# A change to a kernel

A Trainium2 kernel in Tile for eight cores. Each change is traced through the code before it is run; then its result is given, and at the end why.

## The reference

~~~python
import numpy as np
import jax
import jax.numpy as jnp
def _softmax(x, axis=-1):
    return jax.nn.softmax(x, axis=axis)
def _gelu(x):
    return jax.nn.gelu(x, approximate=True)
def _silu(x):
    return jax.nn.silu(x)
def _sigmoid(x):
    return jax.nn.sigmoid(x)
def _layernorm(x, axis=-1, eps=1e-05):
    m = jnp.mean(x, axis=axis, keepdims=True)
    v = jnp.var(x, axis=axis, keepdims=True)
    return (x - m) / jnp.sqrt(v + eps)
def _scatter_add(tgt, idx, src, axis=0):
    return tgt.at[idx].add(src)
def _segment_sum(src, seg, n):
    return jax.ops.segment_sum(src, seg, n)
kernel_name = 'mk_metaformer_d1_conv_nhwc768_r2_ca2980'
def setup_float32(seed: int=0):
    np.random.seed(seed)
    _w = jnp.asarray
    def _rec_inputs():
        import jax
        import jax.numpy as jnp
        _gk = jax.random.key(0)
        x = -0.0008768 + 1.001 * jax.random.normal(jax.random.fold_in(_gk, 1), (1, 48, 48, 384), jnp.float32)
        return x
    x = _rec_inputs()
    def _L0_conv_setup():
        import jax, jax.numpy as jnp
        import numpy as np
        NUM_HEADS = 12
        def _rel_gather(rel_pos, size):
            coords = jnp.arange(size)[:, None] - jnp.arange(size)[None, :] + (size - 1)
            return rel_pos[coords]
        key = jax.random.key(0)
        ks = jax.random.split(key, 7)
        B, H, W, C = (1, 48, 48, 384)
        hd = C // NUM_HEADS
        s = 0.02
        return {'x': jax.random.normal(ks[0], (B, H, W, C), jnp.float32), 'qkv_w': jax.random.normal(ks[1], (C, 3 * C), jnp.float32) * s, 'qkv_b': jax.random.normal(ks[2], (3 * C,), jnp.float32) * s, 'proj_w': jax.random.normal(ks[3], (C, C), jnp.float32) * s, 'proj_b': jax.random.normal(ks[4], (C,), jnp.float32) * s, 'rel_pos_h': jax.random.normal(ks[5], (2 * H - 1, hd), jnp.float32) * s, 'rel_pos_w': jax.random.normal(ks[6], (2 * W - 1, hd), jnp.float32) * s}
    _L0_conv_all = _L0_conv_setup()
    _L0_conv_in = {k: v for k, v in _L0_conv_all.items() if k in ('qkv_w', 'qkv_b', 'proj_w', 'proj_b', 'rel_pos_h', 'rel_pos_w')}
    del _L0_conv_all
    def _L0_ffn_setup():
        import jax, jax.numpy as jnp
        import numpy as np
        B, T, D = (4, 1024, 384)
        E, F, K = (8, 4 * 384, 2)
        key = jax.random.key(0)
        ks = jax.random.split(key, 5)
        s = 0.02
        return {'x': jax.random.normal(ks[0], (B, T, D), dtype=jnp.float32), 'Wg': jax.random.normal(ks[1], (D, E), dtype=jnp.float32) * s, 'bg': jnp.zeros((E,), dtype=jnp.float32), 'W1': jax.random.normal(ks[2], (E, D, F), dtype=jnp.float32) * s, 'b1': jnp.zeros((E, F), dtype=jnp.float32), 'W2': jax.random.normal(ks[3], (E, F, D), dtype=jnp.float32) * s, 'b2': jnp.zeros((E, D), dtype=jnp.float32)}
    _L0_ffn_all = _L0_ffn_setup()
    _L0_ffn_in = {k: v for k, v in _L0_ffn_all.items() if k in ('Wg', 'bg', 'W1', 'b1', 'W2', 'b2')}
    del _L0_ffn_all
    return {'x': x, 'L0_conv_qkv_w': _L0_conv_in['qkv_w'], 'L0_conv_qkv_b': _L0_conv_in['qkv_b'], 'L0_conv_proj_w': _L0_conv_in['proj_w'], 'L0_conv_proj_b': _L0_conv_in['proj_b'], 'L0_conv_rel_pos_h': _L0_conv_in['rel_pos_h'], 'L0_conv_rel_pos_w': _L0_conv_in['rel_pos_w'], 'L0_ffn_Wg': _L0_ffn_in['Wg'], 'L0_ffn_bg': _L0_ffn_in['bg'], 'L0_ffn_W1': _L0_ffn_in['W1'], 'L0_ffn_b1': _L0_ffn_in['b1'], 'L0_ffn_W2': _L0_ffn_in['W2'], 'L0_ffn_b2': _L0_ffn_in['b2']}
def reference_float32(x, L0_conv_qkv_w, L0_conv_qkv_b, L0_conv_proj_w, L0_conv_proj_b, L0_conv_rel_pos_h, L0_conv_rel_pos_w, L0_ffn_Wg, L0_ffn_bg, L0_ffn_W1, L0_ffn_b1, L0_ffn_W2, L0_ffn_b2):
    import jax
    import jax.numpy as jnp
    def _L0_conv_ref(x, qkv_w, qkv_b, proj_w, proj_b, rel_pos_h, rel_pos_w):
        import jax, jax.numpy as jnp
        import numpy as np
        NUM_HEADS = 12
        def _rel_gather(rel_pos, size):
            coords = jnp.arange(size)[:, None] - jnp.arange(size)[None, :] + (size - 1)
            return rel_pos[coords]
        B, H, W, C = x.shape
        nh = NUM_HEADS
        hd = C // nh
        scale = hd ** (-0.5)
        S = H * W
        qkv = x @ qkv_w + qkv_b
        qkv = qkv.reshape(B, S, 3, nh, hd).transpose(2, 0, 3, 1, 4)
        qkv = qkv.reshape(3, B * nh, S, hd)
        q, k, v = (qkv[0], qkv[1], qkv[2])
        attn = jnp.einsum('bqd,bkd->bqk', q * scale, k)
        Rh = _rel_gather(rel_pos_h, H)
        Rw = _rel_gather(rel_pos_w, W)
        qr = q.reshape(B * nh, H, W, hd)
        rel_h = jnp.einsum('bhwc,hkc->bhwk', qr, Rh)
        rel_w = jnp.einsum('bhwc,wkc->bhwk', qr, Rw)
        bias = (rel_h[..., :, None] + rel_w[..., None, :]).reshape(B * nh, S, S)
        attn = jax.nn.softmax(attn + bias, axis=-1)
        out = jnp.einsum('bqk,bkd->bqd', attn, v)
        out = out.reshape(B, nh, H, W, hd).transpose(0, 2, 3, 1, 4).reshape(B, H, W, C)
        return out @ proj_w + proj_b
    def _L0_ffn_ref(x, Wg, bg, W1, b1, W2, b2):
        import jax, jax.numpy as jnp
        import numpy as np
        B, T, D = (4, 1024, 384)
        E, F, K = (8, 4 * 384, 2)
        b, t, d = x.shape
        x_flat = x.reshape(-1, d)
        n = x_flat.shape[0]
        gates = jax.nn.softmax(x_flat @ Wg + bg, axis=-1)
        topk_g, topk_i = jax.lax.top_k(gates, K)
        combine = jnp.zeros((n, W1.shape[0]), dtype=gates.dtype)
        combine = combine.at[jnp.arange(n)[:, None], topk_i].add(topk_g)
        h = jnp.einsum('nd,edf->enf', x_flat, W1) + b1[:, None, :]
        h = jax.nn.gelu(h, approximate=False)
        y = jnp.einsum('enf,efd->end', h, W2) + b2[:, None, :]
        out = jnp.einsum('ne,end->nd', combine, y)
        return out.reshape(b, t, d)
    def _gn(v, G=32, eps=1e-05):
        B_, H_, W_, C_ = v.shape
        g = v.reshape(B_, H_, W_, G, C_ // G)
        m = jnp.mean(g, axis=(1, 2, 4), keepdims=True)
        s = jnp.var(g, axis=(1, 2, 4), keepdims=True)
        return ((g - m) / jnp.sqrt(s + eps)).reshape(v.shape)
    def _ln_c(v, eps=1e-06):
        m = jnp.mean(v, axis=-1, keepdims=True)
        s = jnp.var(v, axis=-1, keepdims=True)
        return (v - m) / jnp.sqrt(s + eps)
    def _ln_t(v, eps=1e-05):
        m = jnp.mean(v, axis=-1, keepdims=True)
        s = jnp.var(v, axis=-1, keepdims=True)
        return (v - m) / jnp.sqrt(s + eps)
    def _to_tokens(v):
        B_, H_, W_, C_ = v.shape
        return v.reshape(B_, H_ * W_, C_)
    def _from_tokens(t, like):
        return t.reshape(like.shape)
    x = x + _L0_conv_ref(_ln_c(x), L0_conv_qkv_w, L0_conv_qkv_b, L0_conv_proj_w, L0_conv_proj_b, L0_conv_rel_pos_h, L0_conv_rel_pos_w)
    t = _to_tokens(x)
    t = t + _L0_ffn_ref(_ln_t(t), L0_ffn_Wg, L0_ffn_bg, L0_ffn_W1, L0_ffn_b1, L0_ffn_W2, L0_ffn_b2)
    x = _from_tokens(t, x)
    return x
_drawn_inputs = setup_float32
def setup_float32(seed=0):
    import zlib
    import numpy as np
    out = dict(_drawn_inputs(seed))
    spreads = {'L0_ffn_bg': (0.0, 2.0), 'L0_ffn_b1': (0.0, 2.0), 'L0_ffn_b2': (0.0, 1.835)}
    factors = {'L0_conv_qkv_w': 8.0,
     'L0_conv_qkv_b': 6.826,
     'L0_conv_proj_w': 6.761,
     'L0_conv_proj_b': 19.401,
     'L0_conv_rel_pos_h': 8.0,
     'L0_conv_rel_pos_w': 8.0,
     'L0_ffn_Wg': 3.56,
     'L0_ffn_W1': 6.917,
     'L0_ffn_W2': 3.501}
    for name, (base, spread) in spreads.items():
        noise = np.random.default_rng([zlib.crc32(name.encode()), seed]).standard_normal(out[name].shape)
        drawn = base * np.exp(spread * noise) if base else spread * noise
        out[name] = jnp.asarray(drawn.astype(out[name].dtype))
    for name, factor in factors.items():
        out[name] = (out[name] * factor).astype(out[name].dtype)
    return out
def setup_inputs():
    return {k: jnp.asarray(v).astype(jnp.bfloat16) for k, v in setup_float32(0).items()}
def reference(**inputs):
    out = reference_float32(**{k: v.astype(jnp.float32) for k, v in inputs.items()})
    return jax.tree.map(lambda v: v.astype(jnp.bfloat16), out)
~~~

## The kernel

This version passes the check below. Parts that the changes do not touch are left out, as marked.

~~~python
from contextlib import ExitStack
import concourse.bass as bass
from concourse import mybir
from concourse.libnrt import PhysicalAddress, get_dma_mask_from_physical, logical_to_physical_core_id
from concourse.kernels.custom_comms.mesh import (
    tile_mesh_alltoall_device,
)
BF = mybir.dt.bfloat16
F32 = mybir.dt.float32
F16 = mybir.dt.float16
I32 = mybir.dt.int32
U32 = mybir.dt.uint32
ACTF = mybir.ActivationFunctionType
ALU = mybir.AluOpType
AX = mybir.AxisListType
GROUPS = [list(range(8))]
SCALE = 32 ** -0.5
SHIFT = 40.0
NT = 288
NSLOT = 576
HEADS = [2, 0, 1]
LMIN, LMAX = 1e-25, 1e30
def input_shard_spec():
    return {}
def kernel(tc, ins, outs):
# ... lines 26 to 36 left out
    PE, ACT, DVE, POOL = (mybir.EngineType.PE, mybir.EngineType.Activation, mybir.EngineType.DVE,
                          mybir.EngineType.Pool)
    es = ExitStack()
    with es:
# ... lines 41 to 45 left out
        stat = es_c.enter_context(tc.sbuf_pool(name="stat", bufs=3))
# ... lines 47 to 51 left out
        relw_in = pre.tile([95, 3, 32], BF, name="relw_in")
        relA_in = pre.tile([47, 3, 32], BF, name="relA_in")
        relB_in = pre.tile([47, 3, 32], BF, name="relB_in")
        nc.scalar.dma_start(out=relw_in[:], in_=rpw[:, :].unsqueeze(1).broadcast_to([95, 3, 32]))
        nc.scalar.dma_start(out=relA_in[:], in_=rph[24:71, :].unsqueeze(1).broadcast_to([47, 3, 32]))
        xt = [pre.tile([128, 3, 384], BF, name=f"xt{b}") for b in range(6)]
        wqkv = pre.tile([128, 3, 3, 96], BF, name="wqkv")
        qb = pre.tile([96, 1], BF, name="qb")
        def load_own(c):
            nc.sync.dma_start(
                out=xt[c][:], in_=x[bass.ds(hf * 1152 + c * 384, 384), :].rearrange("(b p) c -> p b c", p=128))
        def load_w(t):
            nc.sync.dma_start(
                out=wqkv[:, :, t, :],
                in_=qkv_w[:, bass.ds(g * 96 + t * 384, 96)].rearrange("(n p) f -> p n f", p=128))
# ... lines 67 to 78 left out
        wp = early.tile([96, 4, 384], BF, name="wp")
        nc.sync.dma_start(out=wp[:], in_=proj_w.rearrange("(g d) f -> d g f", d=96))
        bv = early.tile([96, 4], BF, name="bv")
        with nc.allow_non_contiguous_dma(reason="tiny"):
            nc.sync.dma_start(out=bv[:], in_=qkv_b[768:1152].rearrange("(g d) -> d g", d=96))
        pbT = early.tile([128, 3], BF, name="pbT")
        with nc.allow_non_contiguous_dma(reason="tiny"):
            nc.sync.dma_start(out=pbT[:], in_=proj_b.rearrange("(n p) -> p n", p=128))
        pb = early.tile([1, 384], BF, name="pb")
        nc.sync.dma_start(out=pb[:], in_=proj_b[:].unsqueeze(0))
        wgt = early.tile([128, 3, 8], BF, name="wgt")
        nc.sync.dma_start(out=wgt[:], in_=Wg.rearrange("(n p) e -> p n e", p=128))
        bgt = early.tile([96, 8], BF, name="bgt")
        nc.sync.dma_start(out=bgt[:], in_=bg[:].partition_broadcast(96))
        b1in = early.tile([96, 128], BF, name="b1in")
        nc.sync.dma_start(out=b1in[:], in_=b1.rearrange("e (n p) -> (e n) p", p=128))
        b2in = early.tile([24, 128], BF, name="b2in")
        nc.sync.dma_start(out=b2in[:], in_=b2.rearrange("e (n p) -> (e n) p", p=128))
        xloc = early.tile([96, 3, 384], BF, name="xloc")
# ... lines 98 to 104 left out
        def load_expert(e, pool):
            t1 = pool.tile([128, 3, 1536], BF, name=f"w1_{e}")
            nc.sync.dma_start(out=t1[:], in_=W1[e].rearrange("(n p) f -> p n f", p=128))
            t2 = pool.tile([128, 12, 384], BF, name=f"w2_{e}")
            nc.sync.dma_start(out=t2[:], in_=W2[e].rearrange("(n p) f -> p n f", p=128))
            w1t[e] = t1
            w2t[e] = t2
        for e in range(5):
            load_expert(e, wts)
        identf = const.tile([128, 128], F32, name="identf")
        ident = const.tile([128, 128], BF, name="ident")
        identh = const.tile([128, 128], F16, name="identh")
        nhalf = const.tile([128, 9], F32, name="nhalf")
        jrev = pre.tile([95, 95], BF, name="jrev")
        zer = attc.tile([128, 297], BF, name="zer")
        junk = pre.tile([128, 512], BF, name="junk")
        relT = pre.tile([96, 24, 96], BF, name="relT")
        relW = pre.tile([96, 48, 96], BF, name="relW")
        kaug = attc.tile([128, 3, 2304], F16, name="kaug")
        qaug = attc.tile([128, 3, 1152], F16, name="qaug")
        vaug = attc.tile([128, 18, 3, 33], F16, name="vaug")
        attn = attc.tile([128, 9, 96], F16, name="attn")
        half1 = attc.tile([128, 3, 9, 33], F32, name="half1")
        okt = attc.tile([128, 3, 9], F32, name="okt")
        xT = pre.tile([128, 3, 2304], F16, name="xT")
        qst = pre.tile([96, 1152], F16, name="qst")
        kst = pre.tile([96, 2304], F16, name="kst")
        ones = early.tile([128, 128], BF, name="ones")
        upper = early.tile([96, 96], BF, name="upper")
        iota576 = early.tile([96, NSLOT], F16, name="iota576")
        iota8 = early.tile([96, 8], F32, name="iota8")
        b1T = early.tile([128, 96], F32, name="b1T")
        b2T = early.tile([128, 24], F32, name="b2T")
        x2 = early.tile([96, 3, 384], F32, name="x2")
        wgc = early.tile([128, 3, 8], F32, name="wgc")
        wgh = early.tile([128, 2, 3, 8], BF, name="wgh")
        wpgf = early.tile([96, 4, 8], F32, name="wpgf")
        wpg = early.tile([96, 4, 2, 8], F16, name="wpg")
        xg = early.tile([96, 3, 8], F32, name="xg")
        recv = early.tile([128, 9, 96], F16, name="recv")
        def windows(a, n, w):
            return bass.AP(a.tensor, a.offset, [a.ap[0], [1, n], [1, w]])
        lnst = {}
        def ln_stats(c, ks=(0, 1, 2)):
            if 0 in ks:
                lnst[c] = (stat.tile([128, 3, 2], F32, name="mv"), stat.tile([128, 3, 6], F32, name="st"))
            mv, st = lnst[c]
            for k in ks:
                nc.vector.bn_stats(out=st[:, k, :], in_=xt[c][:, k, :])
            if 2 not in ks:
                return
            for k in range(3):
                nc.vector.bn_aggr(out=mv[:, k, :], in_=st[:, k, :])
            rs = stat.tile([128, 3], F32, name="rs")
            nc.vector.tensor_scalar(rs[:], mv[:, :, 1], 1e-6, None, op0=ALU.add)
            nc.gpsimd.tensor_tensor(out=rs[:], in0=rs[:], in1=nhalf[:, 0:3], op=ALU.pow)
            lnst[c] = (mv, rs)
        def ln_norm(c):
            mv, rs = lnst[c]
            xn = pre.tile([128, 3, 384], F16, name="xn", bufs=3)
            for k in range(3):
                nc.vector.tensor_scalar(xn[:, k, :], xt[c][:, k, :], mv[:, k, 0:1], rs[:, k:k + 1],
                                  op0=ALU.subtract, op1=ALU.mult)
            lnst[c] = xn
        def k_mms(ps, c):
            for n in range(3):
                nc.tensor.matmul(ps, wqkv[:, n, 1, :], xT[:, n, c * 384:(c + 1) * 384], start=n == 0, stop=n == 2)
        def v_mms(ps, c):
            for k in range(3):
                kb = 3 * c + k
                for n in range(3):
                    nc.tensor.matmul(ps[:, k, :], xT[:, n, kb * 128:(kb + 1) * 128], wqkv[:, n, 2, :], start=n == 0, stop=n == 2)
        def k_evac(ps, c):
            cs = slice(c * 384, (c + 1) * 384)
            nc.vector.tensor_scalar(kst[:, cs], ps[0:96, :], SCALE, None, op0=ALU.mult)
            for hh in HEADS:
                nc.gpsimd.tensor_copy(kaug[96:128, hh, cs], kst[32 * hh:32 * hh + 32, cs])
        def k_first(ps, c):
            nc.vector.tensor_scalar(kaug[96:128, 2, c * 384:(c + 1) * 384], ps[64:96, 0:384], SCALE, None, op0=ALU.mult)
        def k_rest(ps, c, dve=False):
            cs = slice(c * 384, (c + 1) * 384)
            if dve:
                nc.vector.tensor_scalar(kst[0:64, cs], ps[0:64, 0:384], SCALE, None, op0=ALU.mult)
            else:
                nc.scalar.activation(out=kst[0:64, cs], in_=ps[0:64, 0:384], func=ACTF.Copy, scale=SCALE)
            for hh in range(2):
                nc.gpsimd.tensor_copy(kaug[96:128, hh, cs], kst[32 * hh:32 * hh + 32, cs])
        def v_evac(ps, c):
            nc.vector.tensor_copy(vaug[:, 3 * c:3 * c + 3, :, 0:32], ps.rearrange("p k (h d) -> p k h d", h=3))
        qv = qaug[:, :, :].rearrange("p h (i w) -> p w h i", w=48)
        qs = qst[:, :].rearrange("p (i w) -> p w i", w=48)
        def relh_mms(pss, col, i0, n):
            for i in range(i0, i0 + n):
                for hh in pss:
                    r = slice(32 * hh, 32 * hh + 32)
                    nc.tensor.matmul(pss[hh][0:96, col + (i - i0) * 48:col + (i - i0 + 1) * 48], relT[r, 23 - i, :],
                                     qst[r, 48 * i:48 * i + 48], start=True, stop=True)
        def relw_mms(pss, col, w0, n):
            for w in range(w0, w0 + n):
                for hh in pss:
                    r = slice(32 * hh, 32 * hh + 32)
                    nc.tensor.matmul(pss[hh][0:96, col + (w - w0) * 24:col + (w - w0 + 1) * 24], relW[r, 47 - w, :],
                                     qs[r, w, :], start=True, stop=True)
        def relw_evac(ps, hh, w0, n):
            nc.vector.tensor_tensor(out=qv[0:96, w0:w0 + n, hh, :], in0=ps[:, 0:24 * n].rearrange("p (w i) -> p w i", i=24),
                                    in1=qv[0:96, w0:w0 + n, hh, :], op=ALU.add)
        with tc.manual_schedule(engines={PE, ACT, DVE, POOL}):
            nc.gpsimd.memset(identf[:], 1.0)
# ... lines 213 to 219 left out
            nc.gpsimd.memset(relW[:, :, 0:48], 0.0)
            nc.gpsimd.memset(vaug[:, :, :, 32:33], 1.0)
            nc.vector.memset(junk[:], 0.5)
            nc.vector.memset(zer[:], 0.0)
            nc.vector.tensor_copy(ident[:], identf[:])
            nc.vector.tensor_copy(identh[:], identf[:])
            nc.vector.tensor_tensor(
                out=kaug[0:96, 2, :].rearrange("p (a b) -> p a b", a=48),
                in0=ident[0:96, 0:48].unsqueeze(2).broadcast_to([96, 48, 48]),
                in1=ident[0:96, 48:96].unsqueeze(1).broadcast_to([96, 48, 48]), op=ALU.add)
            turn = [0]
            def bank(dt=F32, at=None):
                if at is None:
                    at = turn[0] % 7
                    turn[0] += 1
                return prep.tile([128, 512 if dt == F32 else 1024], dt, name="bk", tag=f"bk{at}")
# ... lines 236 to 238 left out
            def keep_warm(n, at=None):
                if at is not None:
                    spare = bank(at=at)
                    for _ in range(n):
                        nc.tensor.matmul(spare[:], junk[:, 0:128], junk[:], start=True, stop=True)
                    return
                for _ in range(n):
                    nc.tensor.matmul(warm[:], junk[:, 0:128], junk[:], start=True, stop=True)
            keep_warm(5)
            pr = bank(BF)
# ... lines 249 to 257 left out
            def st_tr(c):
                xn = lnst[c]
                for cb in range(3):
                    ps = bank(F16)
                    for k in range(3):
                        nc.tensor.transpose(ps[:, k * 128:(k + 1) * 128], xn[:, k, cb * 128:(cb + 1) * 128], identh[:])
                    (nc.scalar.copy if c < 2 else nc.vector.tensor_copy)(xT[:, cb, c * 384:(c + 1) * 384], ps[:, 0:384])
            def q_mm(c):
                cs = slice(c * 384, (c + 1) * 384)
                ps = bank()
                for n in range(3):
                    nc.tensor.matmul(ps[0:96, 0:384], wqkv[:, n, 0, :], xT[:, n, cs], start=n == 0, stop=n == 2)
                nc.scalar.activation(out=qst[:, cs], in_=ps[0:96, 0:384], func=ACTF.Identity, bias=qb[:, :])
                for hh in HEADS:
                    nc.gpsimd.tensor_copy(qaug[96:128, hh, cs], qst[32 * hh:32 * hh + 32, cs])
            def k_mm(c, at):
                pk = bank(at=at)
                k_mms(pk[0:96, 0:384], c)
                return pk
            ln_stats(0)
            ln_stats(1)
# ... lines 279 to 292 left out
            def rel_h(ps, hh, i0, n):
                nc.scalar.copy(qaug[0:96, hh, 48 * i0:48 * (i0 + n)], ps[0:96, 0:48 * n])
# ... lines 295 to 304 left out
            nc.gpsimd.affine_select(out=upper[:], in_=ones[0:96, 0:96], pattern=[[1, 96]], compare_op=ALU.is_gt, fill=0.0,
                                    base=0, channel_multiplier=-1)
            nc.gpsimd.iota(iota576[:], [[1, NSLOT]], base=0, channel_multiplier=0, allow_small_or_imprecise_dtypes=True)
            nc.gpsimd.iota(iota8[:], [[1, 8]], base=0, channel_multiplier=0, allow_small_or_imprecise_dtypes=True)
            rel_h(ra[2], 2, 0, 10)
            rel_h(rb[2], 2, 10, 10)
# ... lines 311 to 332 left out
            for k in range(2):
                nc.tensor.matmul(first[0][k][:], kaug[:, 2, 0:128], qaug[:, 2, 512 * k:512 * k + 512], start=True, stop=True)
            pts = {}
            def exp_first(ti):
                pts[ti] = ppool.tile([128, 1024], BF, name="pt")
                for k in range(2):
                    nc.scalar.activation(out=pts[ti][:, 512 * k:512 * k + 512], in_=first[ti][k][:], func=ACTF.Exp, bias=-SHIFT)
            exp_first(0)
            first[1] = [bank(at=2), bank(at=3)]
            nc.tensor.matmul(first[1][0][:, 0:128], kaug[:, 2, 0:128], qaug[:, 2, 1024:1152], start=True, stop=True)
            nc.tensor.matmul(first[1][0][:, 128:512], kaug[:, 2, 128:256], qaug[:, 2, 0:384], start=True, stop=True)
            nc.tensor.matmul(first[1][1][:], kaug[:, 2, 128:256], qaug[:, 2, 384:896], start=True, stop=True)
            exp_first(1)
            pk1 = k_mm(1, 7)
            k_first(pk1, 1)
            first[2] = [bank(at=4), bank(at=5)]
            nc.tensor.matmul(first[2][0][:, 0:256], kaug[:, 2, 128:256], qaug[:, 2, 896:1152], start=True, stop=True)
            nc.tensor.matmul(first[2][0][:, 256:512], kaug[:, 2, 256:384], qaug[:, 2, 0:256], start=True, stop=True)
            nc.tensor.matmul(first[2][1][:], kaug[:, 2, 256:384], qaug[:, 2, 256:768], start=True, stop=True)
            k_rest(pk1, 1, True)
            exp_first(2)
            es_p.close()
            spool = es_q.enter_context(tc.psum_pool(name="spool", bufs=3, reuse_waits="tile"))
            misc = es_q.enter_context(tc.psum_pool(name="misc", bufs=1, reuse_waits="tile"))
            todo = []
            def t_tr(c, cb):
                xn = lnst[c]
                ps = misc.tile([128, 3, 128], F16, name="mtr", tag="m")
                for k in range(3):
                    nc.tensor.transpose(ps[:, k, :], xn[:, k, cb * 128:(cb + 1) * 128], identh[:])
                nc.vector.tensor_copy(xT[:, cb, c * 384:(c + 1) * 384], ps[:].rearrange("p a b -> p (a b)"))
            def t_k(c):
                ps = misc.tile([128, 384], F32, name="mk", tag="m")
                k_mms(ps[0:96, :], c)
                k_evac(ps[:], c)
            def t_v(c):
                ps = misc.tile([128, 3, 96], F32, name="mvv", tag="m")
                v_mms(ps[:], c)
                v_evac(ps[:], c)
            def t_w(hh, w0, n):
                ps = misc.tile([96, 512], F32, name="mw", tag="m")
                relw_mms({hh: ps}, 0, w0, n)
                relw_evac(ps[:], hh, w0, n)
            todo += [lambda: t_v(1), lambda: t_k(2), lambda: t_w(0, 13, 21), lambda: t_w(0, 34, 14), lambda: t_v(2),
                     lambda: t_w(1, 13, 21), lambda: t_w(1, 34, 14)]
            for c in range(3, 6):
                for cb in range(3):
# ... lines 380 to 382 left out
            ln_at = {}
            for c, ts in ((3, (4, 6, 7, 9)), (4, (12, 13, 14, 16)), (5, (21, 22, 23, 25))):
                for k in range(3):
                    ln_at[ts[k]] = lambda c=c, k=k: ln_stats(c, (k,))
                ln_at[ts[3]] = lambda c=c: ln_norm(c)
            def p_b():
                ps = misc.tile([128, 128], BF, name="mb", tag="m")
                nc.tensor.transpose(ps[:, 0:96], b1in[:], ident[0:96, 0:96])
                nc.tensor.transpose(ps[:, 96:120], b2in[:], ident[0:24, 0:24])
                nc.vector.tensor_copy(b1T[:], ps[:, 0:96])
                nc.vector.tensor_copy(b2T[:], ps[:, 96:120])
            wgf = attc.tile([128, 3, 8], F32, name="wgf")
            cmean = attc.tile([128, 128], F32, name="cmean")
            def p_wg():
                nc.gpsimd.memset(cmean[:], 1.0 / 384.0)
                nc.vector.tensor_copy(wgf[:], wgt[:])
            def p_wg2():
                ps = misc.tile([128, 8], F32, name="mg", tag="m")
                for n in range(3):
                    nc.tensor.matmul(ps[:], cmean[:], wgf[:, n, :], start=n == 0, stop=n == 2)
                nc.vector.tensor_tensor(out=wgc[:], in0=wgf[:], in1=ps[:].unsqueeze(1).broadcast_to([128, 3, 8]), op=ALU.subtract)
                nc.vector.tensor_copy(wgh[:, 0, :, :], wgc[:])
                nc.vector.tensor_tensor(out=wgh[:, 1, :, :], in0=wgc[:], in1=wgh[:, 0, :, :], op=ALU.subtract)
            wpTs, xrTs = {}, {}
            def p_wpg(gg):
                wpT = attc.tile([128, 3, 96], BF, name="wpT")
                ps = misc.tile([128, 3, 96], BF, name="mwt", tag="m")
                for n in range(3):
                    nc.tensor.transpose(ps[:, n, :], wp[:, gg, n * 128:(n + 1) * 128], ident[0:96, 0:96])
                nc.vector.tensor_copy(wpT[:], ps[:])
                wpTs[gg] = wpT
            def p_wpg2(gg):
                wpT = wpTs[gg]
                ps = misc.tile([96, 2, 8], F32, name="mwg", tag="m")
                for n in range(3):
                    nc.tensor.matmul(ps[:], wpT[:, n, :], wgh[:, :, n, :], start=n == 0, stop=n == 2)
                nc.vector.tensor_copy(wpgf[:, gg, :], ps[:, 0, :])
                nc.vector.tensor_tensor(out=wpgf[:, gg, :], in0=wpgf[:, gg, :], in1=ps[:, 1, :], op=ALU.add)
                nc.vector.tensor_copy(wpg[:, gg, 0, :], wpgf[:, gg, :])
                nc.vector.tensor_tensor(out=wpg[:, gg, 1, :], in0=wpgf[:, gg, :], in1=wpg[:, gg, 0, :], op=ALU.subtract)
            def p_xT(T):
                xrT = attc.tile([128, 3, 96], BF, name="xrT")
                ps = misc.tile([128, 3, 96], BF, name="mxt", tag="m")
                for n in range(3):
                    nc.tensor.transpose(ps[:, n, :], xloc[0:96, T, n * 128:(n + 1) * 128], ident[0:96, 0:96])
                nc.vector.tensor_copy(xrT[:], ps[:])
                xrTs[T] = xrT
            def p_xT2(T):
                xrT = xrTs[T]
                pg = misc.tile([96, 2, 8], F32, name="mxg", tag="m")
                for n in range(3):
                    nc.tensor.matmul(pg[:], xrT[:, n, :], wgh[:, :, n, :], start=n == 0, stop=False)
                for n in range(3):
                    nc.tensor.matmul(pg[:], pbT[:, n:n + 1].broadcast_to([128, 96]), wgh[:, :, n, :], start=False, stop=n == 2)
                nc.vector.tensor_copy(xg[:, T, :], pg[:, 0, :])
                nc.vector.tensor_tensor(out=xg[:, T, :], in0=xg[:, T, :], in1=pg[:, 1, :], op=ALU.add)
            posts = [p_b, p_wg, p_wg2]
            for gg in range(4):
                posts += [lambda gg=gg: p_wpg(gg), lambda gg=gg: p_wpg2(gg)]
            for T in range(3):
                posts += [lambda T=T: p_xT(T), lambda T=T: p_xT2(T)]
            units = [(hh, kb, q) for half in range(2) for hh in HEADS for kb in range(9 * half, 9 * half + 9) for q in range(9)]
            tiles = [units[u0:u0 + 8] for u0 in range(0, len(units), 8)]
            accs, sps = {}, {}
            def s_tile(ti):
                us = tiles[ti]
                sp = spool.tile([128, 1024], F32, name="sp")
                sps[ti] = sp
                i = 0
                while i < len(us):
                    hh, kb, q = us[i]
                    j = i
                    while j < len(us) and us[j][:2] == (hh, kb) and j // 4 == i // 4:
                        j += 1
                    nc.tensor.matmul(sp[:, i * 128:j * 128], kaug[:, hh, kb * 128:(kb + 1) * 128],
                                     qaug[:, hh, q * 128:(q + j - i) * 128], start=True, stop=True)
                    i = j
            def pv_tile(ti):
                for i, (hh, kb, q) in enumerate(tiles[ti]):
                    if kb % 9 == 0 and q == 0:
                        accs[hh] = misc.tile([128, 9, 33], F32, name="acc", bufs=1)
                        nc.tensor.matmul(accs[hh][:].rearrange("p a b -> p (a b)"), ident[:], zer[:], start=True, stop=False,
                                         skip_group_check=True)
                    nc.tensor.matmul(accs[hh][:, q, :], pts[ti][:, i * 128:(i + 1) * 128], vaug[:, kb, hh, :], start=False,
                                     stop=kb % 9 == 8 and q == 8, skip_group_check=True)
                    if kb == 8 and q == 8:
                        nc.vector.tensor_copy(half1[:, hh, :, :], accs[hh][:])
                    if kb == 17 and q == 8:
                        full = stat.tile([128, 9, 33], F32, name="full", bufs=1)
                        nc.vector.tensor_tensor(out=full[:], in0=accs[hh][:], in1=half1[:, hh, :, :], op=ALU.add)
                        last = hh == HEADS[-1]
                        if last:
                            okf = attc.tile([128, 27], BF, name="okf")
                            lall = okt[:].rearrange("p a b -> p (a b)")
                            nc.vector.tensor_copy(okt[:, hh, :], full[:, :, 32])
                            nc.vector.tensor_scalar(okf[:], lall, LMIN, None, op0=ALU.is_ge)
                            nc.vector.scalar_tensor_tensor(out=okf[:], in0=lall, scalar=LMAX, in1=okf[:], op0=ALU.is_le,
                                                           op1=ALU.mult)
                            pok = misc.tile([1, 27], F32, name="pok", tag="m")
                            nc.tensor.matmul(pok[:], ones[:, 0:1], okf[:], start=True, stop=True)
                        else:
                            nc.gpsimd.tensor_copy(okt[:, hh, :], full[:, :, 32])
                        rl = stat.tile([128, 9], F32, name="rl")
                        nc.vector.reciprocal(rl[:], full[:, :, 32])
                        nc.vector.tensor_tensor(out=attn[:, :, 32 * hh:32 * hh + 32], in0=full[:, :, 0:32],
                                                in1=rl[:].unsqueeze(2).broadcast_to([128, 9, 32]), op=ALU.mult)
                        if last:
                            bad = attc.tile([1, 1], I32, name="bad")
                            tot = attc.tile([1, 1], F32, name="tot")
                            nc.vector.tensor_reduce(out=tot[:], in_=pok[:], axis=AX.X, op=ALU.add)
                            nc.vector.tensor_scalar(bad[:], tot[:], 128.0 * 27.0, None, op0=ALU.not_equal)
                            res.append(bad)
# ... lines 495 to 497 left out
            for ti in range(len(tiles) + 1):
                if 3 <= ti < len(tiles):
                    n = len(tiles[ti]) * 128
                    pts[ti] = ppool.tile([128, 1024], BF, name="pt")
                    nc.scalar.activation(out=pts[ti][:, 0:n], in_=sps.pop(ti)[:, 0:n], func=ACTF.Exp, bias=-SHIFT)
                if ti == 0:
                    continue
                if ti == 1:
                    s_tile(3)
                    t_v(0)
                    s_tile(4)
                elif ti == 2:
                    s_tile(5)
                elif 4 <= ti < len(tiles) - 2:
                    s_tile(ti + 2)
                pv_tile(ti - 1)
                if ti >= len(tiles) - 2:
                    spare = spool.tile([128, 1024], F32, name="sp")
                    for _ in range((2, 3, 0)[ti - len(tiles) + 2]):
                        nc.tensor.matmul(spare[:, 0:512], identh[:], kaug[:, 0, 0:512], start=True, stop=True)
                if ti in ln_at:
                    ln_at[ti]()
                if True:
                    if todo and ti in slots:
                        todo.pop(0)()
                        if not todo:
                            es_r.close()
                            late = es.enter_context(tc.sbuf_pool(name="late", bufs=1, side="right"))
                            for e in (5, 6, 7):
                                load_expert(e, late)
                    elif posts and ti in pslots:
                        posts.pop(0)()
            while posts:
# ... lines 531 to 535 left out
        pj = [pjp.tile([96, 384], F32, name=f"pj{T}") for T in range(3)]
        for T in range(3):
            nc.tensor.matmul(pj[T][:], ident[0:96, 0:96], xloc[:, T, :], start=True, stop=False)
            nc.tensor.matmul(pj[T][:], ones[0:1, 0:96], pb[:], start=False, stop=False)
        for k in range(4):
            nc.tensor.matmul(pj[k % 3][:], zer[:, 0:96], w1t[0][:, 0, 0:384], start=False, stop=False)
        flag = nc.values_load(bad[0:1, 0:1], engines=[PE, ACT, DVE, POOL, mybir.EngineType.SP], min_val=0, max_val=1,
                              skip_runtime_bounds_check_because="the flag is 0 or 1")
        with tc.If(flag, preferred_fallthrough_block=False):
            with tc.psum_pool(name="fs", bufs=1) as fs, tc.psum_pool(name="ft", bufs=1) as ft, \
                    tc.sbuf_pool(name="fb", bufs=1) as fb:
                qfl = qaug[:].rearrange("p h t -> p (h t)")
                kfl = kaug[:].rearrange("p h t -> p (h t)")
                vfl = vaug[:].rearrange("p k h d -> p k (h d)")
                afl = attn[:].rearrange("p q f -> p (q f)")
                with tc.For_i(0, 3) as hh:
                    with tc.For_i(0, 9) as q:
                        nm = fb.tile([128, 4], F32, name="nm")
                        def scores(half):
                            srow = fs.tile([128, 1152], F32, name="srow")
                            for k0 in range(0, 1152, 512):
                                w = min(512, 1152 - k0)
                                nc.tensor.matmul(srow[:, k0:k0 + w], qfl[:, bass.ds(hh * 1152 + q * 128, 128)],
                                                 kfl[:, bass.ds(hh * 2304 + half * 1152 + k0, w)], start=True, stop=True)
                            return srow
                        for half in range(2):
                            srow = scores(half)
# ... lines 563 to 565 left out
                        pv = ft.tile([128, 33], F32, name="pv")
                        for half in range(2):
                            srow = scores(half)
                            prow = fb.tile([128, 1152], F16, name="prow")
                            nc.scalar.activation(out=prow[:], in_=srow[:], func=ACTF.Exp, bias=nm[:, 0:1])
                            for kb in range(9):
                                ptp = ft.tile([128, 128], F16, name="ptp")
                                nc.tensor.transpose(ptp[:], prow[:, kb * 128:(kb + 1) * 128], identh[:])
                                pts = fb.tile([128, 128], F16, name="pts", bufs=2)
                                nc.vector.tensor_copy(pts[:], ptp[:])
                                nc.tensor.matmul(pv[:], pts[:], vfl[:, 9 * half + kb, bass.ds(hh * 33, 33)],
                                                 start=half + kb == 0, stop=half == 1 and kb == 8)
                        nc.vector.reciprocal(nm[:, 1:2], pv[:, 32:33])
                        nc.vector.tensor_scalar(afl[:, bass.ds(q * 96 + hh * 32, 32)], pv[:, 0:32], nm[:, 1:2], None,
# ... lines 580 to 584 left out
        xs = mo.tile([128, 3, NSLOT + NT], BF, name="xs")
        y = mo.tile([128, 3, NSLOT + NT], F16, name="y")
        gt = mo.tile([128, 5, 288], F16, name="gt")
        yes = [mo.tile([128, 3, NT], F16, name=f"ye{k}") for k in range(2)]
        mv2 = mo.tile([96, 3, 2], F32, name="mv2")
        rs2 = mo.tile([96, 3], F32, name="rs2")
        lg = mo.tile([96, 3, 8], F32, name="lg")
        mx = mo.tile([96, 3, 8], F32, name="mx")
        mi = mo.tile([96, 3, 8], U32, name="mi")
        mif = mo.tile([96, 3, 2], F32, name="mif")
        cnt = mo.tile([1, 16], I32, name="cnt")
        pos = mo.tile([96, 3, 2], F32, name="pos")
        gv = mo.tile([96, 3, 2], F32, name="gv")
        ex = mo.tile([96, 3, 8], F32, name="ex")
        sm = mo.tile([96, 3], F32, name="sm")
        es_h = ExitStack()
        rt = es_h.enter_context(tc.sbuf_pool(name="rt", bufs=1))
        aT = rt.tile([96, 4, 288], F16, name="aT")
        xnb = rt.tile([96, 3, 384], BF, name="xnb")
        with tc.psum_pool(name="pp", bufs=1) as pp, tc.manual_schedule(engines={PE, ACT, DVE, POOL}):
            def warm_up(n, dst):
                for _ in range(n):
                    nc.tensor.matmul(dst[:], ones[:, 0:96], w1t[0][:, 0, 0:384], start=True, stop=True)
            warm_up(4, pp.tile([96, 384], F32, name="spare", tag="c"))
            nc.gpsimd.memset(xs[:, :, NSLOT:], 0.0)
# ... lines 610 to 613 left out
            for T in range(3):
                pa = pp.tile([96, 3, 128], F16, name="pa", tag="b", bufs=3)
# ... lines 616 to 618 left out
                src = pa[:].rearrange("p q (g j) -> p q g j", g=4)
                nc.vector.tensor_tensor(out=dst, in0=src, op=ALU.add,
                                        in1=bv[:].unsqueeze(1).unsqueeze(3).broadcast_to([96, 3, 4, 32]))
            plg = pp.tile([96, 3, 8], F32, name="plg", tag="c", bufs=1)
            st2 = mo.tile([96, 3, 6], F32, name="st2")
            def p_x2(T):
                for gg in range(4):
                    nc.tensor.matmul(pj[T][:], aT[:, gg, 96 * T:96 * T + 96], wp[:, gg, :], start=False, stop=gg == 3)
                nc.scalar.copy(x2[:, T, :], pj[T][:])
            def p_st(T):
                nc.vector.bn_stats(out=st2[:, T, :], in_=pj[T][:])
            def p_mv(T):
                nc.vector.bn_aggr(out=mv2[:, T, :], in_=st2[:, T, :])
            def p_rs(T):
                ts = slice(0, 1) if T == 0 else slice(1, 3)
                nc.vector.tensor_scalar(rs2[:, ts], mv2[:, ts, 1], 1e-5, None, op0=ALU.add)
                nc.gpsimd.tensor_tensor(out=rs2[:, ts], in0=rs2[:, ts], in1=nhalf[0:96, ts], op=ALU.pow)
            for f, T in ((p_x2, 0), (p_st, 0), (p_x2, 1), (p_mv, 0), (p_st, 1), (p_rs, 0), (p_x2, 2), (p_mv, 1), (p_st, 2),
                         (p_mv, 2), (p_rs, 1)):
                f(T)
            for T in range(3):
                for gg in range(4):
                    for k in range(2):
                        nc.tensor.matmul(plg[:, T, :], aT[:, gg, 96 * T:96 * T + 96], wpg[:, gg, k, :], start=gg + k == 0,
                                         stop=gg == 3 and k == 1)
            warm_up(14, pj[0])
            nc.vector.tensor_tensor(out=lg[:], in0=plg[:], in1=xg[:], op=ALU.add)
            nc.vector.tensor_scalar(xnb[:, 0, :], x2[:, 0, :], mv2[:, 0, 0:1], rs2[:, 0:1], op0=ALU.subtract, op1=ALU.mult)
            nc.vector.tensor_tensor(out=lg[:], in0=lg[:], in1=rs2[:].unsqueeze(2).broadcast_to([96, 3, 8]), op=ALU.mult)
            nc.vector.tensor_tensor(out=lg[:], in0=lg[:], in1=bgt[:].unsqueeze(1).broadcast_to([96, 3, 8]), op=ALU.add)
            for T in range(3):
                nc.vector.max(out=mx[:, T, :], in_=lg[:, T, :])
# ... lines 651 to 653 left out
            oh = rt.tile([96, 3, 2, 8], BF, name="oh")
            gtm = rt.tile([96, 3, 2, 8], BF, name="gtm")
            sel = rt.tile([96, 3, 8], BF, name="sel")
            below = rt.tile([96, 8], BF, name="below")
# ... lines 658 to 664 left out
            ppos = pp.tile([96, 3, 8], F32, name="ppos", tag="d", bufs=1)
            pcnt = pp.tile([128, 16], F32, name="pcnt", tag="c", bufs=1)
# ... lines 667 to 680 left out
            pm = rt.tile([96, 3, 2, 8], F32, name="pm")
# ... lines 682 to 692 left out
        def half_x(half):
            hs = slice(half * 288, half * 288 + 288)
            s2 = hpool.tile([96, 3, 288], BF, name="s2")
            s1 = [hpool.tile([96, 288], F16, name=f"s1{T}", bufs=1) for T in range(3)]
            def one(T):
                nc.vector.tensor_scalar(s1[T][:], iota576[:, hs], pos[:, T, 0:1], None, op0=ALU.is_equal)
            def two(T):
                nc.vector.scalar_tensor_tensor(out=s2[:, T, :], in0=iota576[:, hs], scalar=pos[:, T, 1:2],
                                               in1=s1[T][:], op0=ALU.is_equal, op1=ALU.add)
            return s2, [lambda f=f, T=T: f(T) for f, T in ((one, 0), (one, 1), (two, 0), (one, 2), (two, 1), (two, 2))]
        def gather(s2, order):
            pgx = [pp2.tile([128, 288], F32, name="pgx") for cb in range(3)]
            for T, cb in order:
                nc.tensor.matmul(pgx[cb][:], xnb[:, T, cb * 128:(cb + 1) * 128], s2[:, T, :], start=T == 0, stop=T == 2)
            return pgx
        def x_out(half, pgx, cb, eng):
            eng(xs[:, cb, half * 288:half * 288 + 288], pgx[cb][:])
        skip = "counts of 288 tokens over 8 experts are in range by construction"
        if True:
            hts, regs, xes = {}, {}, {}
            def gates(T):
                if T == 0:
                    nc.vector.tensor_reduce(out=sm[:], in_=ex[:], axis=AX.X, op=ALU.add)
                    nc.vector.reciprocal(sm[:], sm[:])
                    nc.vector.tensor_tensor(out=gv[:], in0=ex[:, :, 0:2], in1=sm[:].unsqueeze(2).broadcast_to([96, 3, 2]),
                                            op=ALU.mult)
                g1 = hpool.tile([96, NSLOT], F16, name="g1", bufs=2)
                g2 = hpool.tile([96, NSLOT], F16, name="g2", bufs=1)
                nc.gpsimd.tensor_scalar(g1[:], iota576[:], pos[:, T, 0:1], gv[:, T, 0:1], op0=ALU.is_equal, op1=ALU.mult)
                nc.gpsimd.tensor_scalar(g2[:], iota576[:], pos[:, T, 1:2], gv[:, T, 1:2], op0=ALU.is_equal, op1=ALU.mult)
                nc.gpsimd.tensor_tensor(out=g1[:], in0=g1[:], in1=g2[:], op=ALU.add)
                return g1
            def scatter(T, g1):
                pgt = fq.tile([128, 5, 96], F16, name="pgt")
                for sb in range(5):
                    w = min(128, NSLOT - sb * 128)
                    nc.tensor.transpose(pgt[0:w, sb, :], g1[:, sb * 128:sb * 128 + w], identh[0:96, 0:96])
                nc.vector.tensor_copy(gt[:, 0:4, T * 96:(T + 1) * 96], pgt[:, 0:4, :])
                nc.vector.tensor_copy(gt[0:64, 4, T * 96:(T + 1) * 96], pgt[0:64, 4, :])
            def prep(p):
                xes[p] = xs
                if p > 0:
                    xes[p] = hpool.tile([128, 3, NT], BF, name="xe")
                    nc.vector.tensor_copy(xes[p][:], xs[:, :, bass.ds(offs[p], NT)])
                regs_of(p)
            def regs_of(p):
                sr = []
                for eng in (nc.tensor, nc.scalar):
                    r = eng.shape_register(p)
                    eng.move_shape([r], [[(1, ns[p])]])
                    sr.append(r)
                regs[p] = sr
            def f1(p, fb):
                sr = regs[p]
                if fb == 0:
                    hts[p] = hpool.tile([128, 12, NT], BF, name="ht")
                e = p
                ps = fp.tile([128, NT], F32, name="f1")
                for cb in range(3):
                    nc.tensor.matmul(ps[:].shape_from_register(sr[0]), w1t[e][:, cb, fb * 128:(fb + 1) * 128],
                                     xes[p][:, cb, 0:NT].shape_from_register(sr[0]), start=cb == 0, stop=cb == 2)
                nc.scalar.activation(out=hts[p][:, fb, :].shape_from_register(sr[1]), in_=ps[:].shape_from_register(sr[1]),
                                     func=ACTF.Gelu, bias=b1T[:, e * 12 + fb:e * 12 + fb + 1])
            def f2(p, fb, yps):
                sr = regs[p]
                e = p
                for cb in range(3):
                    nc.tensor.matmul(yps[cb][:].shape_from_register(sr[0]), w2t[e][:, fb, cb * 128:(cb + 1) * 128],
                                     hts[p][:, fb, :].shape_from_register(sr[0]), start=fb == 0, stop=fb == 11)
# ... lines 762 to 794 left out
            idle = fp.tile([128, NT], F32, name="f1")
# ... lines 796 to 805 left out
            xes[1] = hpool.tile([128, 3, NT], BF, name="xe")
            def xe_part(cb):
                nc.vector.tensor_copy(xes[1][:, cb, :], xs[:, cb, bass.ds(offs[1], NT)])
# ... lines 809 to 819 left out
            for p in range(8):
                yps = [fq.tile([128, NT], F32, name=f"f2_{cb}") if p < 7 else fp.tile([128, NT], F32, name="f1") for cb in range(3)]
# ... lines 822 to 835 left out
            spare = fq.tile([128, 512], F32, name="pgt")
# ... lines 837 to 842 left out
        ys = fin.tile([128, 5, 384], F16, name="ys")
        mine = fin.tile([96, 3, 384], BF, name="mine")
        ov = out.rearrange("(h t q p) c -> t h p q c", h=2, t=3, q=3, p=128)
        with tc.psum_pool(name="cp", bufs=2) as cp:
            for sb in range(5):
                pys = cp.tile([128, 3, 128], F16, name="pys", bufs=5)
# ... lines 849 to 854 left out
            for T in range(3):
                po = cp.tile([96, 384], F32, name="po", bufs=3)
# ... lines 857 to 883 left out
~~~

## The check

Each version is built for the chip and then run in the instruction-level simulator with its race detector on. The run must end, and the outputs must be finite and agree with the reference within bounds. A version can fail by a data race, a semaphore race, a deadlock, NaN or inf, wrong values, a read of memory that it has not written, or a refusal by the build. The simulator fills memory that was never written with NaN and refuses most reads of bytes that still belong to an earlier tile. Tile gives a tile its slot at its first write; tiles of one tag take their slots in the order in which the code first writes them, while other ready work may be reordered; a deadlock over slots is found when the kernel is built. The race detector takes semaphore waits and drains, with what follows from them, as order. Queue order serves between TensorE's matmuls and transposes, except in the row-tile case below; on another engine it does not order a compute instruction's write after an earlier compute instruction's read, whatever the distance. It also counts as data races, when nothing orders them, two engines on one PSUM bank and 32-partition quadrant, reads included; two matmuls from different row tiles of one tiling mode into one bank and quadrant; and two Pool instructions in which different Q7 cores both read or both write the same 16 partitions, the cores being counted from each operand's start partition. A wait on an engine's compute instruction covers its earlier compute instructions. Most reads of SBUF or PSUM bytes last written under another tensor's name are refused, padding included.

## Change 1, to the kernel above

~~~diff
--- before.py
+++ after.py
@@ -443,7 +443,8 @@
                 posts += [lambda T=T: p_xT(T), lambda T=T: p_xT2(T)]
             units = [(hh, kb, q) for half in range(2) for hh in HEADS for kb in range(9 * half, 9 * half + 9) for q in range(9)]
             tiles = [units[u0:u0 + 8] for u0 in range(0, len(units), 8)]
-            accs, sps = {}, {}
+            sps, fulls = {}, {}
+            acc = misc.tile([128, 9, 33], F32, name="acc", bufs=1)
             def s_tile(ti):
                 us = tiles[ti]
                 sp = spool.tile([128, 1024], F32, name="sp")
@@ -459,17 +460,26 @@
                     i = j
             def pv_tile(ti):
                 for i, (hh, kb, q) in enumerate(tiles[ti]):
-                    if kb % 9 == 0 and q == 0:
-                        accs[hh] = misc.tile([128, 9, 33], F32, name="acc", bufs=1)
-                        nc.tensor.matmul(accs[hh][:].rearrange("p a b -> p (a b)"), ident[:], zer[:], start=True, stop=False,
-                                         skip_group_check=True)
-                    nc.tensor.matmul(accs[hh][:, q, :], pts[ti][:, i * 128:(i + 1) * 128], vaug[:, kb, hh, :], start=False,
+                    run = kb // 9 * 3 + HEADS.index(hh)
+                    if kb % 9 == 0 and q in (0, 9 - run):
+                        z0, z1 = (q, 9) if q else (0, 9 - run)
+                        nc.tensor.matmul(acc[:, z0:z1, :].rearrange("p a b -> p (a b)"), ident[:], zer[:, 33 * z0:33 * z1],
+                                         start=True, stop=False, skip_group_check=True)
+                    nc.tensor.matmul(acc[:, q, :], pts[ti][:, i * 128:(i + 1) * 128], vaug[:, kb, hh, :], start=False,
                                      stop=kb % 9 == 8 and q == 8, skip_group_check=True)
-                    if kb == 8 and q == 8:
-                        nc.vector.tensor_copy(half1[:, hh, :, :], accs[hh][:])
-                    if kb == 17 and q == 8:
-                        full = stat.tile([128, 9, 33], F32, name="full", bufs=1)
-                        nc.vector.tensor_tensor(out=full[:], in0=accs[hh][:], in1=half1[:, hh, :, :], op=ALU.add)
+                    cut = 8 - run if run < 5 else 0
+                    if kb % 9 < 8 or q not in (cut - 1, 8):
+                        continue
+                    e0, e1 = (0, cut) if q < 8 else (cut, 9)
+                    if kb == 8:
+                        nc.vector.tensor_copy(half1[:, hh, e0:e1, :], acc[:, e0:e1, :])
+                    else:
+                        if e0 == 0:
+                            fulls[hh] = stat.tile([128, 9, 33], F32, name="full", bufs=1)
+                        full = fulls[hh]
+                        nc.vector.tensor_tensor(out=full[:, e0:e1, :], in0=acc[:, e0:e1, :], in1=half1[:, hh, e0:e1, :], op=ALU.add)
+                        if e1 < 9:
+                            continue
                         last = hh == HEADS[-1]
                         if last:
                             okf = attc.tile([128, 27], BF, name="okf")
~~~

### Trace

1. The diff, in order.
   - `accs, sps = {}, {}` becomes `sps, fulls = {}, {}`, and one tile `acc` of `misc`, [128, 9, 33] F32, is taken once. It holds 9·33·4 = 1188 bytes, within one 2 KiB bank.
   - The zeroing matmul with `start=True` may now occur twice per run: at q = 0 over columns [0, 9 − run), and at q = 9 − run over [9 − run, 9). `zer` is sliced to match.
   - The accumulating matmul writes `acc[:, q, :]` with `start=False`, as before.
   - The evacuation by VectorE is split at `cut` into [0, cut) and [cut, 9), into `half1` or `full`. `full` is kept in `fulls[hh]` across the two parts.

2. Unit numbering. There are 2·3·9·9 = 486 units, in tiles of 8: 60 full tiles and one of 6. A run has 81 units and 81 mod 8 = 1, so run r starts at index r of its tile. Its last 9 units have q = 8 − r..8 in the final tile, at indices 0..r. `HEADS.index(hh)` with `kb // 9 * 3` gives run 0..5 in issue order.

3. Are all columns zeroed once? Run 0: q in (0, 9), and 9 never occurs, so [0, 9) is zeroed at q = 0. Run 1: [0, 8) at q = 0, then [8, 9) at q = 8. Run 3: [0, 6), then [6, 9) at q = 6. Run 5: [0, 4), then [4, 9) at q = 4. The widths match: `zer[:, 33 * z0:33 * z1]` against (z1 − z0)·33. At run 0 that is 297 columns, the width of `zer`. Column coverage is complete, and each zero precedes the first accumulation of its own columns.

4. Are all columns evacuated once, and late enough? Run 0 has cut 8: q = 7 takes [0, 8), q = 8 takes [8, 9). Run 3 has cut 5: q = 4 takes [0, 5), q = 8 takes [5, 9). Run 4 has cut 4. Run 5 has cut 0, so `q not in (-1, 8)` leaves q = 8 alone, which takes (0, 9). Each part is read when kb % 9 is 8 and its columns have had their ninth product, so this split is sound.

5. Could the next run's first zero destroy data not yet evacuated? Run r + 1 first zeroes [0, 8 − r), exactly run r's first evacuated part, cut = 8 − r. Run r's second part [8 − r, 9) is read by an instruction traced before that zero. The data there stays in any case until the second zero.

6. PSUM conflict: VectorE reads [0, cut) of the bank that PE continues to write at [cut, 9). These are disjoint columns of the same bank and quadrants, so address overlap alone would not order them. Both accesses are on the one tile `acc`, and Tile serializes two engines within a tensor by bank. The semaphores follow from that, so no race appears. PE against PE here is full-array work, in queue order.

7. `full`: run 3 takes it at q = 4 because `e0 == 0`, and `fulls[hh]` is found again at q = 8. Run 5 enters with e0 = 0 and e1 = 9. Every element of `full` is written before `full[:, :, 32]` is read, as the `continue` on `e1 < 9` holds the readers back. With `bufs=1`, run 4's first part waits for run 3's readers, which are traced earlier and need nothing from run 4. No cycle over the slot appears. `half1[:, hh, e0:e1, :]` was written whole over two parts by runs 0 to 2 under the same name.

8. Banks: `acc` keeps its own tag with one buffer, beside tag "m" with one and three `sp` tiles of two banks each: 8 banks, as before the change. The tile gets its slot at its first write, in `pv_tile(0)`.

9. What does the second `start=True` do to the first part? The zeroing matmul clears bits as well as writing zeros. The Trainium skill's PSUM page says `first_mm` clears the written-bits over the whole 2 KiB bank in the quadrants the output touches, whichever columns it writes, and leaves the data. A later matmul without it overwrites where the bit is clear.

10. Run 1 (head 0, kb = 0) by hand.
    - q = 0: the zero over [0, 8) sets the bits of columns 0..263. Then kb 0 products for q = 0..7 add onto zero, and the bits remain set.
    - q = 8: the zero over [8, 9) with `start=True` clears the bits of all 512 columns, and sets only columns 264..296 again. kb 0's product for q = 8 then adds there.
    - kb = 1, q = 0: `start=False` onto columns 0..32, whose bits are now clear. It overwrites, so kb 0's product is lost. The same happens for q = 1..7.
    - kb = 2..8 add normally, onto kb 1.

11. The same in the other runs: run 2 loses kb 0 for q < 7, run 3 loses kb 9 for q < 6, run 4 for q < 5, run 5 for q < 4. Run 0 has a single zero and is intact. In the old code one start covered all 297 columns per run, so nothing was cleared after accumulation had begun. `skip_group_check=True` is on these matmuls, so the group check is skipped; the skill states that the chip raises no error here.

12. Does anything hide the loss? Column 32 of `vaug` is 1, so numerator and denominator both lose the 128 keys, and the result is a finite softmax without those keys. With `qkv_w` at 0.16 per element, q and k have spreads near 3. The scaled scores then spread by about 10, so a few keys dominate each row. Where a dominant key lies in the lost block, about one affected row in eighteen per lost block, the attention row changes greatly, and routing may follow.

13. Could the flag send the kernel into the exact fallback? It needs a denominator outside [1e-25, 1e30]. After the shift of 40 that means a sum of exponentials equivalent to a top score below about −17 or above about 109. The remaining 2176 or more keys make the first improbable; the scores make the second so. The wrong rows therefore go through the projection to the output.

14. Weighing: indexing, evacuation order, slots and bank conflicts close. The second `start=True` in a bank with open sums is certain on every schedule, since both matmuls are on TensorE in program order. The values stay finite and written. The forecast is wrong values, from the kb 0 or kb 9 contribution overwritten in runs 1 to 5.

Verdict before the run: it gives wrong values (chance of passing: 4 in 100).

### Result

The version gave wrong values.

~~~text
AssertionError: relative error 3.091034e-01 > 2e-2
assert 0.30910344317937294 < 0.02
~~~

## Trying a fix

Steps 9 to 11 found it: in runs 1 to 5 the zero at `q == 9 - run` repeats `start=True` and clears written-bits under open sums. The message's 0.30910344317937294 against the bound 2e-2 is the resulting loss of kb 0 or kb 9 products. Only the run's first zero may start.

~~~diff
--- before.py
+++ after.py
@@ -465,5 +465,5 @@
                         z0, z1 = (q, 9) if q else (0, 9 - run)
                         nc.tensor.matmul(acc[:, z0:z1, :].rearrange("p a b -> p (a b)"), ident[:], zer[:, 33 * z0:33 * z1],
-                                         start=True, stop=False, skip_group_check=True)
+                                         start=q == 0, stop=False, skip_group_check=True)
                     nc.tensor.matmul(acc[:, q, :], pts[ti][:, i * 128:(i + 1) * 128], vaug[:, kb, hh, :], start=False,
                                      stop=kb % 9 == 8 and q == 8, skip_group_check=True)
~~~

The start at q = 0 clears the whole bank's bits, after every product of the previous run, and sets those of [0, 9 - run). At q = 9 - run the second zero finds its columns' bits clear, so it overwrites the old sums and leaves the other bits set. No instruction, slot or bank access is added. The remaining risk is a second numeric fault in the split evacuation, which the recounted columns do not show. Chance of passing: 93 in 100.

The patched version passed the check.

The run confirms that the patched version passes the check; it was not run on a chip. It does not test the two halves of the split evacuation separately. The patch cures the fault: one start per run remains. It gives up no part of the change, adds no order, and no other printed place needs mending.

## Why change 1 failed

The deciding rule is on the Trainium skill's PSUM page: a start clears the written-bits of the whole 2 KiB bank in the quadrants written, and a later matmul without it overwrites where a bit is clear. Before the change, each run had one start over all 297 columns, ahead of all its products. A chip would be harmed: the page reports this overwrite as measured on trn2, with no error raised.

The trace in hindsight. The forecast was right, by the real cause. Steps 9 and 10 decided it, and step 11's list for the other runs recounts correctly. The patched version bears them out: it alters only the start flag of the second zero.

Step 13 is false in "The remaining 2176 or more keys": head 0 loses blocks in runs 1 and 4, head 1 in runs 2 and 5, so rows with q < 5 and q < 4 lose 256 keys and keep 2048. Its conclusion does not depend on this.

The first result settles the doubt in steps 12 and 13: the loss is large enough to fail, and the fallback did not repair it. The failure came at the comparison, so no race or refusal came first. The magnitudes in step 12 were an estimate.

To carry over. When a change adds a second `start=True` into a PSUM bank, check whether anything in that bank and quadrant already holds a partial sum to which `start=False` products are still to be added; disjoint columns do not protect it from the bank-wide clear.
